# A change to a kernel

A Trainium2 kernel in Tile for eight cores. Each change is traced through the code before it is run; then its result is given, and at the end why.

## The inputs

From the reference program:

~~~python
kernel_name = 'mk_flamingo_gated_d1_seqx_r4_0554d2'
~~~

The reference program's inputs, by name, type and shape, before any split over the cores:

~~~text
x: bfloat16 [8, 256, 256]
ctx_768: bfloat16 [8, 120, 192]
g_xattn: bfloat16 [1]
g_ffn: bfloat16 [1]
L0_xattn_Wq: bfloat16 [256, 512]
L0_xattn_Wk: bfloat16 [192, 512]
L0_xattn_Wv: bfloat16 [192, 512]
L0_xattn_Wout: bfloat16 [512, 256]
L0_xattn_bout: bfloat16 [256]
L0_ffn_gate_w: bfloat16 [256, 8]
L0_ffn_w_gate: bfloat16 [8, 256, 512]
L0_ffn_w_up: bfloat16 [8, 256, 512]
L0_ffn_w_down: bfloat16 [8, 512, 256]
L0_ffn_ws_gate: bfloat16 [256, 512]
L0_ffn_ws_up: bfloat16 [256, 512]
L0_ffn_ws_down: bfloat16 [512, 256]
~~~

## The kernel

This version passes the check below.

~~~python
import concourse.bass as bass
from concourse import mybir
from concourse.libnrt import PhysicalAddress, get_dma_mask_from_physical, logical_to_physical_core_id
from concourse.masks import make_identity
F32 = mybir.dt.float32
BF16 = mybir.dt.bfloat16
ACT = mybir.ActivationFunctionType
ALU = mybir.AluOpType
AX = mybir.AxisListType
HEADS = 8
NCTX = 120
LN_EPS = 1e-5
TOPK_EPS = 1e-20
CAP = 128
def input_shard_spec():
    cores = ("core_a", "core_b", "hbm")
    return {"x": (cores, None, None), "ctx_768": (cores, None, None)}
def kernel(tc, ins, outs):
    nc = tc.nc
    out = outs[0]
    x = ins["x"]
    ctx = ins["ctx_768"]
    from contextlib import ExitStack
    with ExitStack() as es:
        cp = es.enter_context(tc.sbuf_pool(name="const", bufs=1))
        wp = es.enter_context(tc.sbuf_pool(name="work", bufs=1))
        hp = es.enter_context(tc.sbuf_pool(name="hid", bufs=3))
        pp = es.enter_context(tc.psum_pool(name="ps", bufs=6))
        yp = es.enter_context(tc.psum_pool(name="yps", bufs=1))
        def bank(dt=F32):
            n = 512 if dt == F32 else 1024
            return pp.tile([128, n], dt, name="bank", tag="bank")
        xs = cp.tile([128, 2, 256], BF16, name="xs")
        nc.sync.dma_start(out=xs[:], in_=x[0].rearrange("(p t) h -> p t h", t=2))
        cs = cp.tile([NCTX, 192], BF16, name="cs")
        nc.scalar.dma_start(out=cs[:], in_=ctx[0])
        wk = cp.tile([96, 2, 512], BF16, name="wk")
        nc.scalar.dma_start(out=wk[:], in_=ins["L0_xattn_Wk"].rearrange("(p c) n -> p c n", c=2))
        wq = cp.tile([128, 2, 512], BF16, name="wq")
        nc.sync.dma_start(out=wq[:], in_=ins["L0_xattn_Wq"].rearrange("(p c) n -> p c n", c=2))
        nc.scalar.preload_act_table_set("natural_log_exp_and_others")
        wv = cp.tile([96, 2, 512], BF16, name="wv")
        nc.sync.dma_start(out=wv[:], in_=ins["L0_xattn_Wv"].rearrange("(p c) n -> p c n", c=2))
        gx = cp.tile([128, 2], BF16, name="gx")
        nc.sync.dma_start(out=gx[:, 0:1], in_=ins["g_xattn"][:].partition_broadcast(128))
        nc.sync.dma_start(out=gx[:, 1:2], in_=ins["g_ffn"][:].partition_broadcast(128))
        bo = cp.tile([1, 256], BF16, name="bo")
        nc.sync.dma_start(out=bo[:], in_=ins["L0_xattn_bout"][:].unsqueeze(0))
        wo = cp.tile([128, 4, 256], BF16, name="wo")
        nc.sync.dma_start(out=wo[:], in_=ins["L0_xattn_Wout"].rearrange("(k p) n -> p k n", p=128))
        gw = cp.tile([128, 2, 8], BF16, name="gw")
        nc.sync.dma_start(out=gw[:], in_=ins["L0_ffn_gate_w"].rearrange("(p c) e -> p c e", c=2))
        WG, WU, WD = [], [], []
        srcs = [("L0_ffn_ws_gate", "L0_ffn_ws_up", "L0_ffn_ws_down", None)] + [
            ("L0_ffn_w_gate", "L0_ffn_w_up", "L0_ffn_w_down", e) for e in range(8)
        ]
        for i, (g, u, d, e) in enumerate(srcs):
            sel = (lambda n: ins[n] if e is None else ins[n][e])
            tg = cp.tile([128, 2, 512], BF16, name=f"wg{i}")
            nc.sync.dma_start(out=tg[:], in_=sel(g).rearrange("(p c) n -> p c n", c=2))
            tu = cp.tile([128, 2, 512], BF16, name=f"wu{i}")
            nc.sync.dma_start(out=tu[:], in_=sel(u).rearrange("(p c) n -> p c n", c=2))
            td = cp.tile([128, 4, 256], BF16, name=f"wd{i}")
            nc.sync.dma_start(out=td[:], in_=sel(d).rearrange("(p c) n -> p c n", c=4))
            WG.append(tg), WU.append(tu), WD.append(td)
        order = es.enter_context(ExitStack())
        order.enter_context(
            tc.manual_schedule(
                engines={mybir.EngineType.PE, mybir.EngineType.Activation, mybir.EngineType.DVE, mybir.EngineType.Pool}
            )
        )
        ident = cp.tile([128, 128], BF16, name="ident")
        make_identity(nc, ident[:])
        ones = cp.tile([128, 128], BF16, name="ones")
        nc.vector.memset(ones[:], 1.0)
        eps = cp.tile([128, 1], F32, name="eps")
        nc.vector.memset(eps[:], LN_EPS)
        kbd = cp.tile([128, 4, 2, NCTX], BF16, name="kbd")
        nc.vector.memset(kbd[:], 0.0)
        vx = cp.tile([NCTX, 8, 65], BF16, name="vx")
        nc.vector.memset(vx[:, :, 64:65], 1.0)
        upper = cp.tile([128, 128], BF16, name="upper")
        nc.gpsimd.memset(upper[:], 1.0)
        nc.gpsimd.affine_select(
            out=upper[:], in_=upper[:], compare_op=ALU.is_gt, fill=0.0, base=0, pattern=[[1, 128]], channel_multiplier=-1
        )
        ioti = cp.tile([128, 256], mybir.dt.int32, name="ioti")
        nc.gpsimd.iota(ioti[:], pattern=[[1, 256]], base=1, channel_multiplier=0)
        iot = cp.tile([128, 256], BF16, name="iot")
        nc.gpsimd.tensor_copy(iot[:], ioti[:])
        euler = cp.tile([128, 16], F32, name="euler")
        nc.gpsimd.memset(euler[:], 2.718281828459045)
        every = cp.tile([128, 7, 2, 256], BF16, name="every")
        nc.gpsimd.memset(every[:], 0.0)
        po = [yp.tile([128, 512], F32, name=f"po{t}", tag=f"yb{t}") for t in range(2)]
        def warm(n):
            for _ in range(n):
                nc.tensor.matmul(po[1][:, 256:384], ones[:], ones[:], start=True, stop=True, skip_group_check=True)
        warm(24)
        pc = bank(BF16)
        pcv = pc[:96, 0:240].rearrange("p (c n) -> p c n", c=2)
        for c in range(2):
            nc.tensor.transpose(pcv[:, c, :], cs[:, c::2], ident[:NCTX, :NCTX])
        cT = cp.tile([96, 2, NCTX], BF16, name="cT")
        nc.scalar.copy(cT[:], pcv)
        warm(11)
        def stats(srcs, nm):
            st = wp.tile([128, 2, 6], F32, name="st" + nm)
            mv = wp.tile([128, 2, 2], F32, name="mv" + nm)
            for t in range(2):
                nc.vector.bn_stats(out=st[:, t, :], in_=srcs[t])
            for t in range(2):
                nc.vector.bn_aggr(out=mv[:, t, :], in_=st[:, t, :])
            return mv
        def rstd(mv, nm):
            lv = wp.tile([128, 2], F32, name="lv" + nm)
            rs = wp.tile([128, 2], F32, name="rs" + nm)
            nc.scalar.activation(lv[:], mv[:, :, 1], ACT.Ln, bias=eps[:])
            nc.scalar.activation(rs[:], lv[:], ACT.Exp, scale=-0.5)
            return rs
        mv1 = stats([xs[:, t, :] for t in range(2)], "1")
        rs1 = rstd(mv1, "1")
        xn = wp.tile([128, 2, 256], BF16, name="xn")
        for t in range(2):
            nc.vector.tensor_scalar(
                xn[:, t, :], xs[:, t, :], mv1[:, t, 0:1], rs1[:, t : t + 1], ALU.subtract, ALU.mult
            )
        def kcopy(m2, eng):
            pkv = pks[m2][:, 0:240].rearrange("p (m n) -> p m n", m=2)
            eng(kbd[0:64, 2 * m2 : 2 * m2 + 2, 0, :], pkv[0:64])
            eng(kbd[64:128, 2 * m2 : 2 * m2 + 2, 1, :], pkv[64:128])
        def transpose_tokens(src, nm):
            dst = wp.tile([128, 2, 256], BF16, name=nm)
            pss = [bank(BF16), bank(BF16)]
            for t in range(2):
                for c in range(2):
                    nc.tensor.transpose(pss[c][:, t * 128 : (t + 1) * 128], src[:, t, c::2], ident[:])
            nc.vector.tensor_copy(dst[:, 0, :], pss[0][:, 0:256])
            nc.scalar.copy(dst[:, 1, :], pss[1][:, 0:256])
            return dst
        xT = transpose_tokens(xn, "xT")
        pks = [bank(), bank()]
        for m in range(4):
            pkv = pks[m // 2][:, 0:240].rearrange("p (m n) -> p m n", m=2)
            for c in range(2):
                nc.tensor.matmul(pkv[:, m % 2, :], wk[:, c, m * 128 : (m + 1) * 128], cT[:, c, :], start=(c == 0), stop=(c == 1))
        kcopy(0, nc.vector.tensor_copy)
        qT = wp.tile([128, 4, 256], BF16, name="qT")
        pqs = [bank(), bank()]
        for k in range(4):
            for c in range(2):
                nc.tensor.matmul(
                    pqs[k // 2][:, (k % 2) * 256 : (k % 2 + 1) * 256], wq[:, c, k * 128 : (k + 1) * 128], xT[:, c, :],
                    start=(c == 0), stop=(c == 1),
                )
        nc.scalar.mul(qT[:, 0:2, :], pqs[0][:].rearrange("p (m n) -> p m n", m=2), 0.125)
        nc.vector.tensor_scalar(qT[:, 2:4, :], pqs[1][:].rearrange("p (m n) -> p m n", m=2), 0.125, None, ALU.mult)
        kcopy(1, nc.scalar.copy)
        negm = wp.tile([128, 2, 8], BF16, name="negm")
        eT = wp.tile([NCTX, 8, 256], BF16, name="eT")
        att = wp.tile([128, 2, 512], BF16, name="att")
        rsum = wp.tile([128, 2, 8], F32, name="rsum")
        aT = wp.tile([128, 4, 256], BF16, name="aT")
        def maxes(g):
            for t in range(2):
                psim = bank()
                sv = psim[:, 0:480].rearrange("p (h n) -> p h n", h=4)
                for pr in range(2):
                    k = g * 2 + pr
                    nc.tensor.matmul(
                        psim[:, pr * 240 : (pr + 1) * 240],
                        qT[:, k, t * 128 : (t + 1) * 128],
                        kbd[:, k].rearrange("p a n -> p (a n)"),
                        start=True, stop=True,
                    )
                nc.vector.tensor_reduce(out=negm[:, t, g * 4 : g * 4 + 4], in_=sv, axis=AX.X, op=ALU.max, negate=True)
        pst = {}
        def sims(k):
            pst[k] = bank()
            v = pst[k][:].rearrange("p (a n) -> p a n", a=2)
            for a in range(2):
                nc.tensor.matmul(
                    v[:NCTX, a, :], kbd[:, k, a, :], qT[:, k, :], start=(a == 0), stop=False, skip_group_check=True
                )
        def exps(k):
            v = pst[k][:].rearrange("p (a n) -> p a n", a=2)
            for t in range(2):
                for a in range(2):
                    nc.tensor.matmul(
                        v[:NCTX, a, t * 128 : (t + 1) * 128],
                        negm[:, t, 2 * k + a : 2 * k + a + 1].to_broadcast([128, NCTX]),
                        ident[:],
                        start=False, stop=(a == 1 and t == 1), skip_group_check=True,
                    )
            nc.scalar.activation(eT[:, 2 * k : 2 * k + 2, :], v[:NCTX], ACT.Exp)
        pav = {}
        def av(g):
            for t in range(2):
                pav[g, t] = bank()
                pavv = pav[g, t][:, 0:260].rearrange("p (h d) -> p h d", h=4)
                for j in range(4):
                    h = g * 4 + j
                    nc.tensor.matmul(pavv[:, j, :], eT[:, h, t * 128 : (t + 1) * 128], vx[:, h, :], start=True, stop=True)
        def norm(g):
            for t in range(2):
                pavv = pav[g, t][:, 0:260].rearrange("p (h d) -> p h d", h=4)
                r = rsum[:, t, g * 4 : g * 4 + 4]
                nc.vector.reciprocal(r, pavv[:, :, 64])
                nc.vector.scalar_tensor_tensor(
                    att[:, t, g * 256 : (g + 1) * 256].rearrange("p (h d) -> p h d", h=4),
                    pavv[:, :, 0:64], tg2[:, 0:1],
                    r.unsqueeze(2).to_broadcast([128, 4, 64]),
                    ALU.mult, ALU.mult,
                )
        pat = {}
        def att_t(g, t):
            pat[g, t] = bank(BF16)
            ptv = pat[g, t][:, 0:256].rearrange("p (k n) -> p k n", k=2)
            for k in range(2):
                nc.tensor.transpose(ptv[:, k, :], att[:, t, (2 * g + k) * 128 : (2 * g + k + 1) * 128], ident[:])
        def att_copy(g, t, eng):
            eng(aT[:, 2 * g : 2 * g + 2, t * 128 : (t + 1) * 128], pat[g, t][:, 0:256].rearrange("p (k n) -> p k n", k=2))
        def wout(ks, t):
            for k in ks:
                nc.tensor.matmul(
                    po[t][:, 0:256], aT[:, k, t * 128 : (t + 1) * 128], wo[:, k, :],
                    start=False, stop=(k == 3), skip_group_check=True,
                )
        tgc = wp.tile([128, 2], F32, name="tgc")
        tg2 = cp.tile([128, 2], F32, name="tg2")
        tgb = wp.tile([1, 256], BF16, name="tgb")
        nc.vector.tensor_scalar(tgc[:], gx[:], 30.0, -30.0, ALU.min, ALU.max)
        maxes(0)
        nc.scalar.activation(tgc[:], tgc[:], ACT.Exp, scale=2.0)
        pv = bank()
        for c in range(2):
            nc.tensor.matmul(pv[:NCTX, :], cT[:, c, :], wv[:, c, :], start=(c == 0), stop=(c == 1))
        nc.scalar.copy(vx[:, :, 0:64], pv[:NCTX, :].rearrange("p (h d) -> p h d", h=8))
        sims(0)
        sims(1)
        maxes(1)
        exps(0)
        exps(1)
        sims(2)
        sims(3)
        nc.vector.tensor_scalar(tgc[:], tgc[:], 1.0, None, ALU.add)
        nc.vector.reciprocal(tgc[:], tgc[:])
        nc.vector.tensor_scalar(tg2[:], tgc[:], -2.0, 1.0, ALU.mult, ALU.add)
        exps(2)
        exps(3)
        av(0)
        norm(0)
        nc.vector.tensor_scalar(tgb[:], bo[:], tg2[0:1, 0:1], None, ALU.mult)
        pgs = bank()
        for c in range(2):
            nc.tensor.matmul(pgs[:, 0:8], ones[:], gw[:, c, :], start=(c == 0), stop=(c == 1))
        gws = wp.tile([128, 2, 8], F32, name="gws")
        gwc = wp.tile([128, 2, 2, 8], BF16, name="gwc")
        for c in range(2):
            nc.vector.scalar_tensor_tensor(gws[:, c, :], pgs[:, 0:8], -1.0 / 256.0, gw[:, c, :], ALU.mult, ALU.add)
        nc.vector.tensor_copy(gwc[:, 0], gws[:])
        nc.vector.tensor_tensor(gwc[:, 1], gws[:], gwc[:, 0], ALU.subtract)
        for t in range(2):
            nc.tensor.matmul(po[t][:, 0:256], ident[:], xs[:, t, :], start=True, stop=False, skip_group_check=True)
        av(1)
        norm(1)
        for t in range(2):
            att_t(0, t)
            att_copy(0, t, nc.scalar.copy)
        for t in range(2):
            nc.tensor.matmul(po[t][:, 0:256], ones[0:1, :], tgb[:], start=False, stop=False, skip_group_check=True)
        att_t(1, 0)
        att_copy(1, 0, nc.scalar.copy)
        wout((0, 1), 0)
        att_t(1, 1)
        att_copy(1, 1, nc.vector.tensor_copy)
        wout((0, 1), 1)
        for t in range(2):
            wout((2, 3), t)
        h1 = wp.tile([128, 2, 256], BF16, name="h1")
        l1 = wp.tile([128, 2, 256], BF16, name="l1")
        x2 = wp.tile([128, 2, 256], BF16, name="x2")
        wb = bank()
        def warm2(n):
            for _ in range(n):
                nc.tensor.matmul(wb[:, 0:128], ones[:], ones[:], start=True, stop=True)
        warm2(10)
        mv2 = stats([po[t][:, 0:256] for t in range(2)], "2")
        for t in range(2):
            nc.scalar.copy(h1[:, t, :], po[t][:, 0:256])
        rs2 = rstd(mv2, "2")
        nc.vector.tensor_tensor(l1[:, 0, :], po[0][:, 0:256], h1[:, 0, :], ALU.subtract)
        nmr = wp.tile([128, 1], F32, name="nmr")
        nc.vector.scalar_tensor_tensor(nmr[:], mv2[:, 1, 0:1], -1.0, rs2[:, 1:2], ALU.mult, ALU.mult)
        hrs = wp.tile([128, 2], F32, name="hrs")
        nc.gpsimd.tensor_scalar(hrs[:], rs2[:], 0.5, None, ALU.mult)
        nc.vector.tensor_scalar(x2[:, 0, :], po[0][:, 0:256], mv2[:, 0, 0:1], rs2[:, 0:1], ALU.subtract, ALU.mult)
        nc.scalar.activation(x2[:, 1, :], po[1][:, 0:256], ACT.Identity, bias=nmr[:], scale=rs2[:, 1:2])
        nc.vector.tensor_tensor(l1[:, 1, :], po[1][:, 0:256], h1[:, 1, :], ALU.subtract)
        ph = bank(BF16)
        phv = ph[:, 0:512].rearrange("p (c n) -> p c n", c=2)
        for t in range(2):
            for c in range(2):
                nc.tensor.transpose(phv[:, c, t * 128 : (t + 1) * 128], h1[:, t, c::2], ident[:])
        warm2(10)
        h1T = wp.tile([128, 2, 256], BF16, name="h1T")
        nc.scalar.copy(h1T[:], phv)
        junk = wp.tile([128, 1], F32, name="junk")
        nc.scalar.activation(junk[:], h1T[:, 0, 0:1], ACT.Silu)
        x2T = wp.tile([128, 2, 256], BF16, name="x2T")
        pss = [bank(BF16), bank(BF16)]
        for t in range(2):
            for c in range(2):
                nc.tensor.transpose(pss[c][:, t * 128 : (t + 1) * 128], x2[:, t, c::2], ident[:])
        for c in range(2):
            nc.vector.tensor_copy(x2T[:, c, :], pss[c][:, 0:256])
        l1T = wp.tile([128, 2, 256], BF16, name="l1T")
        pl = bank(BF16)
        plv = pl[:, 0:512].rearrange("p (c n) -> p c n", c=2)
        for t in range(2):
            for c in range(2):
                nc.tensor.transpose(plv[:, c, t * 128 : (t + 1) * 128], l1[:, t, c::2], ident[:])
        nc.vector.tensor_copy(l1T[:], plv)
        pr_ = bank()
        prv = pr_[:, 0:16].rearrange("p (t e) -> p t e", t=2)
        ppos = bank()
        gbank, ubank = [bank(), bank()], [bank(), bank()]
        y = yp.tile([128, 2, 256], F32, name="y", tag="yb0")
        yop = yp.tile([128, 512], F32, name="yop", tag="yb1")
        sgs, hids = {}, {}
        def activate(key, b):
            sgs[key] = hp.tile([128, 512], BF16, name="sg", tag="sg")
            nc.scalar.activation(sgs[key][:], gbank[b][:], ACT.Silu)
        def product(key, b):
            hids[key] = hp.tile([128, 512], BF16, name="hd", tag="hd")
            nc.vector.tensor_tensor(hids[key][:], ubank[b][:], sgs[key][:], ALU.mult)
        def shared_product(key, b, half):
            if half == 0:
                hids[key] = hp.tile([128, 512], BF16, name="hd", tag="hd")
            o = slice(half * 256, (half + 1) * 256)
            nc.vector.scalar_tensor_tensor(
                hids[key][:, o], ubank[b][:, o], tg2[:, 1:2], sgs[key][:, o], ALU.mult, ALU.mult
            )
        def shared_mm(half, ps, w):
            for j in range(2):
                for c in range(2):
                    nc.tensor.matmul(
                        ps[:, j * 256 : (j + 1) * 256], w[:, c, half * 2 + j :: 4], x2T[:, c, :], start=(c == 0), stop=(c == 1)
                    )
        shared_mm(0, gbank[0], WG[0])
        activate("s0", 0)
        for t in range(2):
            terms = [(h1T, 0), (h1T, 1), (l1T, 0)]
            for i, (src, part) in enumerate(terms):
                for c in range(2):
                    nc.tensor.matmul(
                        prv[:, t, :], src[:, c, t * 128 : (t + 1) * 128], gwc[:, part, c, :],
                        start=(i == 0 and c == 0), stop=(i == 2 and c == 1),
                    )
        shared_mm(0, ubank[0], WU[0])
        shared_mm(1, gbank[1], WG[0])
        activate("s1", 1)
        shared_mm(1, ubank[1], WU[0])
        for t in range(2):
            nc.tensor.matmul(y[:, t, :], ident[:], h1[:, t, :], start=(t == 0), stop=False, skip_group_check=True)
            nc.tensor.matmul(y[:, t, :], ident[:], l1[:, t, :], start=False, stop=False, skip_group_check=True)
        mx = wp.tile([128, 2, 8], F32, name="mx")
        mr = wp.tile([128, 2, 8], F32, name="mr")
        for t in range(2):
            nc.vector.max(out=mx[:, t, :], in_=prv[:, t, :])
        nc.vector.memset(mx[:, :, 2:8], 3.0e38)
        for t in range(2):
            nc.vector.match_replace(out=mr[:, t, :], in_to_replace=mx[:, t, :], in_values=prv[:, t, :], imm_value=-3.0e38)
        mask = wp.tile([128, 2, 8], BF16, name="mask")
        nc.vector.tensor_tensor(mask[:], mr[:], prv, ALU.not_equal)
        shared_product("s0", 0, 0)
        pposv = ppos[:, 0:16].rearrange("p (t e) -> p t e", t=2)
        nc.tensor.matmul(pposv[:, 0, :], upper[:], mask[:, 0, :], start=True, stop=True)
        nc.tensor.matmul(pposv[:, 1, :], ones[:], mask[:, 0, :], start=True, stop=False)
        nc.tensor.matmul(pposv[:, 1, :], upper[:], mask[:, 1, :], start=False, stop=True)
        for t in range(2):
            nc.tensor.matmul(ppos[0:1, 32:40], ones[:, 0:1], mask[:, t, :], start=(t == 0), stop=(t == 1))
        slot = wp.tile([128, 2, 8], F32, name="slot")
        nc.vector.scalar_tensor_tensor(slot[:], pposv, 1.0, mask[:], ALU.add, ALU.mult)
        G = cp.tile([128, 8, 2, CAP], BF16, name="G")
        def onehot(e):
            for t in range(2):
                nc.vector.tensor_scalar(G[:, e, t, :], iot[:, 0:CAP], slot[:, t, e : e + 1], None, ALU.is_equal)
        cnt = wp.tile([1, 8], mybir.dt.int32, name="cnt")
        nc.vector.tensor_scalar(cnt[:], ppos[0:1, 32:40], float(CAP), 1.0, ALU.min, ALU.max)
        onehot(0)
        shared_product("s0", 0, 1)
        onehot(1)
        shared_product("s1", 1, 0)
        shared_product("s1", 1, 1)
        dl = wp.tile([128, 2, 8], F32, name="dl")
        th = wp.tile([128, 2, 8], F32, name="th")
        nc.vector.tensor_tensor(dl[:], prv, mx[:, :, 0:1].to_broadcast([128, 2, 8]), ALU.subtract)
        for t in range(2):
            nc.scalar.activation(th[:, t, :], dl[:, t, :], ACT.Tanh, scale=hrs[:, t : t + 1])
        pe_ = wp.tile([128, 2, 8], F32, name="pe")
        nc.vector.tensor_scalar(pe_[:], th[:], -1.0, 1.0, ALU.mult, ALU.add)
        nc.vector.reciprocal(pe_[:], pe_[:])
        nc.vector.scalar_tensor_tensor(pe_[:], th[:], 1.0, pe_[:], ALU.add, ALU.mult)
        pm = wp.tile([128, 2, 8], F32, name="pm")
        nc.vector.tensor_tensor(pm[:], pe_[:], mask[:], ALU.mult)
        ss = wp.tile([128, 2, 2], F32, name="ss")
        nc.vector.tensor_reduce(out=ss[:, 0, :], in_=pe_[:], axis=AX.X, op=ALU.add)
        nc.vector.tensor_reduce(out=ss[:, 1, :], in_=pm[:], axis=AX.X, op=ALU.add)
        den = wp.tile([128, 2], F32, name="den")
        nc.vector.scalar_tensor_tensor(den[:], ss[:, 0, :], TOPK_EPS, ss[:, 1, :], ALU.mult, ALU.add)
        rd = wp.tile([128, 2], F32, name="rd")
        nc.vector.reciprocal(rd[:], den[:])
        wt = wp.tile([128, 2, 8], F32, name="wt")
        nc.vector.scalar_tensor_tensor(
            wt[:], pm[:], tg2[:, 1:2], rd[:].unsqueeze(2).to_broadcast([128, 2, 8]), ALU.mult, ALU.mult
        )
        D = cp.tile([128, 8, 2, 128], BF16, name="D")
        for e in range(8):
            for t in range(2):
                (nc.vector if e == 0 else nc.gpsimd).tensor_scalar(D[:, e, t, :], ident[:], wt[:, t, e : e + 1], None, ALU.mult)
        xgp = bank()
        sp = bank()
        xgs, ssb, yos = {}, {}, {}
        def shared_down(half):
            hd = hids[f"s{half}"]
            for j in range(2):
                m = half * 2 + j
                for t in range(2):
                    nc.tensor.matmul(
                        y[:, t, :], hd[:, j * 256 + t * 128 : j * 256 + (t + 1) * 128], WD[0][:, m, :],
                        start=False, stop=False, skip_group_check=True,
                    )
        def load_widths():
            _, ns = nc.values_load_multi_w_load_instructions(
                cnt[0:1, 0:8], engines=[mybir.EngineType.PE], min_val=1, max_val=CAP,
                skip_runtime_bounds_check_because="cnt is clamped to 1 .. CAP when it is written",
            )
            regs = [nc.tensor.shape_register(e) for e in range(8)]
            for e in range(8):
                nc.tensor.move_shape([regs[e]], [[(1, ns[e])]])
            return regs
        def gather(e, dynamic=True):
            for c in range(2):
                for t in range(2):
                    o, r = xgp[:, c * CAP : (c + 1) * CAP], G[:, e, t, :]
                    if dynamic:
                        o, r = o.shape_from_register(widths[e]), r.shape_from_register(widths[e])
                    nc.tensor.matmul(o, x2[:, t, c::2], r, start=(t == 0), stop=(t == 1), skip_group_check=True)
            xgs[e] = hp.tile([128, 2, CAP], BF16, name="xg", tag="xg")
            nc.scalar.copy(xgs[e][:], xgp[:, 0 : 2 * CAP].rearrange("p (c n) -> p c n", c=2))
        def gate_up(e):
            b = e % 2
            for ps, w in ((gbank[b], WG[e + 1]), (ubank[b], WU[e + 1])):
                for m in range(4):
                    for c in range(2):
                        nc.tensor.matmul(
                            ps[:, m * CAP : (m + 1) * CAP].shape_from_register(widths[e]), w[:, c, m::4],
                            xgs[e][:, c, :].shape_from_register(widths[e]),
                            start=(c == 0), stop=(c == 1), skip_group_check=True,
                        )
            activate(e, b)
        def scatter_weights(e):
            for t in range(2):
                nc.tensor.matmul(sp[:CAP, t * 128 : (t + 1) * 128], G[:, e, t, :], D[:, e, t, :], start=True, stop=True)
            ssb[e] = hp.tile([128, 2, 128], BF16, name="ssb", tag="ssb")
            nc.scalar.copy(ssb[e][:CAP], sp[:CAP, 0:256].rearrange("p (t n) -> p t n", t=2))
        def down(e):
            for m in range(4):
                nc.tensor.matmul(
                    yop[:CAP, 0:256], hids[e][:, m * CAP : (m + 1) * CAP], WD[e + 1][:, m, :], start=(m == 0), stop=(m == 3)
                )
            yos[e] = hp.tile([128, 256], BF16, name="yo", tag="yo")
            nc.vector.tensor_copy(yos[e][:CAP], yop[:CAP, 0:256])
        def scatter(e, last=False):
            for t in range(2):
                nc.tensor.matmul(
                    y[:, t, :], ssb[e][:CAP, t, :], yos[e][:CAP, :], start=False, stop=last, skip_group_check=True
                )
        nc.tensor.matmul(xgp[:, 0 : 2 * CAP], ident[:], x2T[:, 0, 0 : 2 * CAP], start=True, stop=True, skip_group_check=True)
        gather(0, dynamic=False)
        widths = load_widths()
        shared_down(0)
        gate_up(0)
        gather(1)
        shared_down(1)
        for e in range(8):
            product(e, e % 2)
            if e + 2 < 8:
                onehot(e + 2)
            if e + 1 < 8:
                gate_up(e + 1)
            scatter_weights(e)
            if e + 2 < 8:
                gather(e + 2)
            down(e)
            if e:
                scatter(e - 1)
        scatter(7, last=True)
        order.close()
        ob = wp.tile([128, 2, 256], BF16, name="ob")
        with tc.collective(replica_groups=[list(range(8))], shared_outs=[every[:]], sems=2) as cc:
            for t in range(2):
                (nc.vector.tensor_copy if t else nc.scalar.copy)(ob[:, t, :], y[:, t, :])
            for arm in tc.SwitchCoreId([mybir.EngineType.Pool], n=128):
                rank = arm.logical % 8
                base = arm.logical - rank
                root = logical_to_physical_core_id(base, arm.node_id_4)
                if rank:
                    dst = PhysicalAddress.from_phys(root, node_id=arm.node_id_4)
                    for t in range(2):
                        cc.remote_dma(
                            every[:, rank - 1, t, :], ob[:, t, :], remote_sem=cc.sems[t],
                            pid=dst.pnc, routing_id=dst.rid,
                            dma_engine_mask=get_dma_mask_from_physical(arm.pa.phys, root),
                        )
                else:
                    inc = 0
                    for r in range(1, 8):
                        src = logical_to_physical_core_id(base + r, arm.node_id_4)
                        inc += bin(get_dma_mask_from_physical(src, root)).count("1")
                    cc.wait_entry_barrier(synchronizes=[every[:]])
                    for t in range(2):
                        cc.wait_inc(cc.sems[t], inc, acquire=[every[:, :, t, :]])
        ov = out.rearrange("r (p t) h -> p r t h", t=2)
        for t in range(2):
            nc.sync.dma_start(out=ov[:, 0, t, :], in_=ob[:, t, :])
            nc.scalar.dma_start(out=ov[:, 1:8, t, :], in_=every[:, :, t, :])
~~~

## The check

Each version is built for the chip and then run in the instruction-level simulator with its race detector on. The run must end, and the outputs must be finite and agree with the reference within bounds. A version can fail by a data race, a semaphore race, a deadlock, NaN or inf, wrong values, a read of memory that it has not written, or a refusal by the build. The simulator fills memory that was never written with NaN and refuses most reads of bytes that still belong to an earlier tile. Tile gives a tile its slot at its first write; tiles of one tag take their slots in the order in which the code first writes them, while other ready work may be reordered; a deadlock over slots is found when the kernel is built. The race detector takes semaphore waits and drains, with what follows from them, as order. Queue order serves between TensorE's matmuls and transposes, except in the row-tile case below; on another engine it does not order a compute instruction's write after an earlier compute instruction's read, whatever the distance. It also counts as data races, when nothing orders them, two engines on one PSUM bank and 32-partition quadrant, reads included; two matmuls from different row tiles of one tiling mode into one bank and quadrant; and two Pool instructions in which different Q7 cores both read or both write the same 16 partitions, the cores being counted from each operand's start partition. A wait on an engine's compute instruction covers its earlier compute instructions. Most reads of SBUF or PSUM bytes last written under another tensor's name are refused, padding included.

## Change 1, to the kernel above

~~~diff
--- before.py
+++ after.py
@@ -289,24 +289,26 @@
         for t in range(2):
             nc.scalar.copy(h1[:, t, :], po[t][:, 0:256])
         rs2 = rstd(mv2, "2")
-        nc.vector.tensor_tensor(l1[:, 0, :], po[0][:, 0:256], h1[:, 0, :], ALU.subtract)
+        for t in range(2):
+            nc.vector.tensor_tensor(l1[:, t, :], po[t][:, 0:256], h1[:, t, :], ALU.subtract)
         nmr = wp.tile([128, 1], F32, name="nmr")
         nc.vector.scalar_tensor_tensor(nmr[:], mv2[:, 1, 0:1], -1.0, rs2[:, 1:2], ALU.mult, ALU.mult)
         hrs = wp.tile([128, 2], F32, name="hrs")
         nc.gpsimd.tensor_scalar(hrs[:], rs2[:], 0.5, None, ALU.mult)
         nc.vector.tensor_scalar(x2[:, 0, :], po[0][:, 0:256], mv2[:, 0, 0:1], rs2[:, 0:1], ALU.subtract, ALU.mult)
         nc.scalar.activation(x2[:, 1, :], po[1][:, 0:256], ACT.Identity, bias=nmr[:], scale=rs2[:, 1:2])
-        nc.vector.tensor_tensor(l1[:, 1, :], po[1][:, 0:256], h1[:, 1, :], ALU.subtract)
-        ph = bank(BF16)
-        phv = ph[:, 0:512].rearrange("p (c n) -> p c n", c=2)
-        for t in range(2):
-            for c in range(2):
-                nc.tensor.transpose(phv[:, c, t * 128 : (t + 1) * 128], h1[:, t, c::2], ident[:])
-        warm2(10)
-        h1T = wp.tile([128, 2, 256], BF16, name="h1T")
+        def transposed(src, nm):
+            ps = bank(BF16)
+            v = ps[:, 0:512].rearrange("p (c n) -> p c n", c=2)
+            for t in range(2):
+                for c in range(2):
+                    nc.tensor.transpose(v[:, c, t * 128 : (t + 1) * 128], src[:, t, c::2], ident[:])
+            return wp.tile([128, 2, 256], BF16, name=nm), v
+        h1T, phv = transposed(h1, "h1T")
+        l1T, plv = transposed(l1, "l1T")
+        warm2(4)
+        nc.vector.tensor_copy(l1T[:], plv)
         nc.scalar.copy(h1T[:], phv)
-        junk = wp.tile([128, 1], F32, name="junk")
-        nc.scalar.activation(junk[:], h1T[:, 0, 0:1], ACT.Silu)
         x2T = wp.tile([128, 2, 256], BF16, name="x2T")
         pss = [bank(BF16), bank(BF16)]
         for t in range(2):
@@ -314,13 +316,8 @@
                 nc.tensor.transpose(pss[c][:, t * 128 : (t + 1) * 128], x2[:, t, c::2], ident[:])
         for c in range(2):
             nc.vector.tensor_copy(x2T[:, c, :], pss[c][:, 0:256])
-        l1T = wp.tile([128, 2, 256], BF16, name="l1T")
-        pl = bank(BF16)
-        plv = pl[:, 0:512].rearrange("p (c n) -> p c n", c=2)
-        for t in range(2):
-            for c in range(2):
-                nc.tensor.transpose(plv[:, c, t * 128 : (t + 1) * 128], l1[:, t, c::2], ident[:])
-        nc.vector.tensor_copy(l1T[:], plv)
+        junk = wp.tile([128, 1], F32, name="junk")
+        nc.scalar.activation(junk[:], h1T[:, 0, 0:1], ACT.Silu)
         pr_ = bank()
         prv = pr_[:, 0:16].rearrange("p (t e) -> p t e", t=2)
         ppos = bank()
@@ -347,8 +344,6 @@
                     nc.tensor.matmul(
                         ps[:, j * 256 : (j + 1) * 256], w[:, c, half * 2 + j :: 4], x2T[:, c, :], start=(c == 0), stop=(c == 1)
                     )
-        shared_mm(0, gbank[0], WG[0])
-        activate("s0", 0)
         for t in range(2):
             terms = [(h1T, 0), (h1T, 1), (l1T, 0)]
             for i, (src, part) in enumerate(terms):
@@ -357,13 +352,9 @@
                         prv[:, t, :], src[:, c, t * 128 : (t + 1) * 128], gwc[:, part, c, :],
                         start=(i == 0 and c == 0), stop=(i == 2 and c == 1),
                     )
+        shared_mm(0, gbank[0], WG[0])
+        activate("s0", 0)
         shared_mm(0, ubank[0], WU[0])
-        shared_mm(1, gbank[1], WG[0])
-        activate("s1", 1)
-        shared_mm(1, ubank[1], WU[0])
-        for t in range(2):
-            nc.tensor.matmul(y[:, t, :], ident[:], h1[:, t, :], start=(t == 0), stop=False, skip_group_check=True)
-            nc.tensor.matmul(y[:, t, :], ident[:], l1[:, t, :], start=False, stop=False, skip_group_check=True)
         mx = wp.tile([128, 2, 8], F32, name="mx")
         mr = wp.tile([128, 2, 8], F32, name="mr")
         for t in range(2):
@@ -373,7 +364,8 @@
             nc.vector.match_replace(out=mr[:, t, :], in_to_replace=mx[:, t, :], in_values=prv[:, t, :], imm_value=-3.0e38)
         mask = wp.tile([128, 2, 8], BF16, name="mask")
         nc.vector.tensor_tensor(mask[:], mr[:], prv, ALU.not_equal)
-        shared_product("s0", 0, 0)
+        dl = wp.tile([128, 2, 8], F32, name="dl")
+        nc.vector.tensor_tensor(dl[:], prv, mx[:, :, 0:1].to_broadcast([128, 2, 8]), ALU.subtract)
         pposv = ppos[:, 0:16].rearrange("p (t e) -> p t e", t=2)
         nc.tensor.matmul(pposv[:, 0, :], upper[:], mask[:, 0, :], start=True, stop=True)
         nc.tensor.matmul(pposv[:, 1, :], ones[:], mask[:, 0, :], start=True, stop=False)
@@ -382,28 +374,33 @@
             nc.tensor.matmul(ppos[0:1, 32:40], ones[:, 0:1], mask[:, t, :], start=(t == 0), stop=(t == 1))
         slot = wp.tile([128, 2, 8], F32, name="slot")
         nc.vector.scalar_tensor_tensor(slot[:], pposv, 1.0, mask[:], ALU.add, ALU.mult)
+        cnt = wp.tile([1, 8], mybir.dt.int32, name="cnt")
+        nc.vector.tensor_scalar(cnt[:], ppos[0:1, 32:40], float(CAP), 1.0, ALU.min, ALU.max)
         G = cp.tile([128, 8, 2, CAP], BF16, name="G")
         def onehot(e):
             for t in range(2):
                 nc.vector.tensor_scalar(G[:, e, t, :], iot[:, 0:CAP], slot[:, t, e : e + 1], None, ALU.is_equal)
-        cnt = wp.tile([1, 8], mybir.dt.int32, name="cnt")
-        nc.vector.tensor_scalar(cnt[:], ppos[0:1, 32:40], float(CAP), 1.0, ALU.min, ALU.max)
         onehot(0)
-        shared_product("s0", 0, 1)
+        shared_mm(1, gbank[1], WG[0])
+        activate("s1", 1)
+        shared_mm(1, ubank[1], WU[0])
+        for half in range(2):
+            shared_product("s0", 0, half)
         onehot(1)
-        shared_product("s1", 1, 0)
-        shared_product("s1", 1, 1)
-        dl = wp.tile([128, 2, 8], F32, name="dl")
+        for half in range(2):
+            shared_product("s1", 1, half)
         th = wp.tile([128, 2, 8], F32, name="th")
-        nc.vector.tensor_tensor(dl[:], prv, mx[:, :, 0:1].to_broadcast([128, 2, 8]), ALU.subtract)
         for t in range(2):
             nc.scalar.activation(th[:, t, :], dl[:, t, :], ACT.Tanh, scale=hrs[:, t : t + 1])
+        pn = wp.tile([128, 2, 8], F32, name="pn")
+        pd = wp.tile([128, 2, 8], F32, name="pd")
         pe_ = wp.tile([128, 2, 8], F32, name="pe")
-        nc.vector.tensor_scalar(pe_[:], th[:], -1.0, 1.0, ALU.mult, ALU.add)
-        nc.vector.reciprocal(pe_[:], pe_[:])
-        nc.vector.scalar_tensor_tensor(pe_[:], th[:], 1.0, pe_[:], ALU.add, ALU.mult)
+        nc.gpsimd.tensor_scalar(pn[:], th[:], 1.0, None, ALU.add)
+        nc.gpsimd.tensor_scalar(pd[:], th[:], -1.0, 1.0, ALU.mult, ALU.add)
+        nc.gpsimd.tensor_tensor(pe_[:], pn[:], pd[:], ALU.divide)
         pm = wp.tile([128, 2, 8], F32, name="pm")
-        nc.vector.tensor_tensor(pm[:], pe_[:], mask[:], ALU.mult)
+        nc.gpsimd.tensor_tensor(pm[:], pe_[:], mask[:], ALU.mult)
+        onehot(2)
         ss = wp.tile([128, 2, 2], F32, name="ss")
         nc.vector.tensor_reduce(out=ss[:, 0, :], in_=pe_[:], axis=AX.X, op=ALU.add)
         nc.vector.tensor_reduce(out=ss[:, 1, :], in_=pm[:], axis=AX.X, op=ALU.add)
@@ -418,7 +415,7 @@
         D = cp.tile([128, 8, 2, 128], BF16, name="D")
         for e in range(8):
             for t in range(2):
-                (nc.vector if e == 0 else nc.gpsimd).tensor_scalar(D[:, e, t, :], ident[:], wt[:, t, e : e + 1], None, ALU.mult)
+                nc.gpsimd.tensor_scalar(D[:, e, t, :], ident[:], wt[:, t, e : e + 1], None, ALU.mult)
         xgp = bank()
         sp = bank()
         xgs, ssb, yos = {}, {}, {}
@@ -437,8 +434,8 @@
                 skip_runtime_bounds_check_because="cnt is clamped to 1 .. CAP when it is written",
             )
             regs = [nc.tensor.shape_register(e) for e in range(8)]
-            for e in range(8):
-                nc.tensor.move_shape([regs[e]], [[(1, ns[e])]])
+            for e in range(0, 8, 4):
+                nc.tensor.move_shape(regs[e : e + 4], [[(1, n)] for n in ns[e : e + 4]])
             return regs
         def gather(e, dynamic=True):
             for c in range(2):
@@ -480,22 +477,30 @@
         nc.tensor.matmul(xgp[:, 0 : 2 * CAP], ident[:], x2T[:, 0, 0 : 2 * CAP], start=True, stop=True, skip_group_check=True)
         gather(0, dynamic=False)
         widths = load_widths()
+        for t in range(2):
+            nc.tensor.matmul(y[:, t, :], ident[:], h1[:, t, :], start=(t == 0), stop=False, skip_group_check=True)
+            nc.tensor.matmul(y[:, t, :], ident[:], l1[:, t, :], start=False, stop=False, skip_group_check=True)
         shared_down(0)
-        gate_up(0)
-        gather(1)
-        shared_down(1)
-        for e in range(8):
-            product(e, e % 2)
-            if e + 2 < 8:
-                onehot(e + 2)
-            if e + 1 < 8:
-                gate_up(e + 1)
-            scatter_weights(e)
-            if e + 2 < 8:
-                gather(e + 2)
-            down(e)
-            if e:
-                scatter(e - 1)
+        for i in range(8):
+            gate_up(i)
+            if i + 1 < 8:
+                gather(i + 1)
+            if i == 0:
+                shared_down(1)
+            if i + 3 < 8:
+                onehot(i + 3)
+            if i >= 1:
+                down(i - 1)
+            if i >= 2:
+                scatter_weights(i - 2)
+            if i >= 3:
+                scatter(i - 3)
+            product(i, i % 2)
+        scatter_weights(6)
+        scatter(5)
+        scatter_weights(7)
+        down(7)
+        scatter(6)
         scatter(7, last=True)
         order.close()
         ob = wp.tile([128, 2, 256], BF16, name="ob")
~~~

### Trace

1. The diff, hunk by hunk.
 - `l1` is now computed for both `t` before `nmr`. It reads `po[0]` and `po[1]`.
 - `transposed` makes one `bank(BF16)` each for `h1` and `l1`. `warm2(10)` becomes `warm2(4)`. The `l1T` copy comes before `h1T`, and `junk` moves after the `x2T` copies.
 - The router matmuls into `prv` precede `shared_mm(0, gbank[0], ...)`. The half-1 shared matmuls move after `onehot(0)`, and the four `y` seed matmuls move after `load_widths()`.
 - `dl` moves up to just after `mask`, and `cnt` moves ahead of `G`. The shared products are regrouped.
 - `pn`, `pd`, `pe_` and `pm` run on GpSimd, and `onehot(2)` comes early. All of `D` is on GpSimd.
 - `move_shape` takes four registers per call.
 - The expert loop becomes a pipeline over tags `xg`, `sg`, `hd`, `ssb`, `yo` (3 slots each), with `yop`, `sp` and `xgp`.

2. `l1` and the `po` readers. `l1[:, 1, :]` reads `po[1]` and `h1[:, 1, :]`, and the latter is written by the ACT copy issued before `rstd`. The ACT `x2[:, 1, :]` also reads `po[1]`, so could VectorE and ScalarE meet in one bank? The Trainium skill's PSUM page counts read against read as a collision. Here `nmr` follows both `l1` instructions on VectorE and the activation takes `bias=nmr[:]`. Waiting on `nmr` covers the earlier VectorE instructions. `x2[:, 0, :]` reads only `po[0]`, which is another bank.

3. Transposes. The PE order is `warm2(10)`, `h1` into bank A, `l1` into bank B, `warm2(4)`, then `x2` into two more. Each transpose tile uses bf16 columns 0..511 of 1024, which is 1 KiB of a bank. `src[:, t, c::2]` is 128 columns. VectorE copies `plv` and ScalarE copies `phv`, in different banks. `l1` on VectorE precedes the `l1T` copy, so PE's wait on `l1` is met before VectorE waits on PE. `h1T` is written before `junk` reads it.

4. Six `bank` slots: does the new first-write order close a cycle? The order is `wb`, A, B, `pss[0]`, `pss[1]`, `pr_`, `gbank[0]`, `ubank[0]`, `ppos`, `gbank[1]`, `ubank[1]`, `xgp`, `sp`. The first six fill the slots.
 - `wb` ends at `warm2(4)`, A at the `h1T` copy, B at `l1T`, and the `pss` pair at `x2T`. None of those copies waits on a later matmul, so `gbank[0]`, `ubank[0]`, `ppos`, `gbank[1]` and `ubank[1]` take those five slots.
 - The six live tiles are then `pr_`, `gbank[0]`, `ubank[0]`, `ppos`, `gbank[1]`, `ubank[1]`. `xgp` needs `pr_`, whose last reader is now `dl`, ahead of `slot`. `sp` needs `ppos`, last read by `cnt`.
 - Both readers are issued on VectorE before anything that needs `xgp`. No wait points backwards.

5. Router waits. PE issues `prv`, `shared_mm(0)` gate and up, then the `ppos` matmuls that wait for `mask`. VectorE reaches `mask` through `max`, `memset` and `match_replace`, all needing only `prv`. Then `slot` and `cnt` wait for `ppos`. The `shared_mm(1)` matmuls follow on PE and wait for nothing on VectorE beyond slots. `shared_product("s0", ...)` needs `activate("s0", 0)`, already issued. `dl` reads `mx[:, :, 0:1]`, which the memset of columns 2:8 leaves alone.

6. GpSimd arithmetic. `pn`, `pd`, `pe_` and `pm` read `th`, written by ScalarE in SBUF, and `mask`, in SBUF as well. No operand is in PSUM, which the PSUM page forbids for this engine. Every operand starts at partition 0 and spans 128, so each Q7 core keeps its own 16 partitions, and Tile tracks the data dependencies. Could `pd` be zero? `dl` is at most 0 and `hrs` is positive, so `th` lies in [-1, 0] and `pd` in [1, 2]. `pn / pd` equals the old product up to rounding. On `ALU.divide` for a GpSimd `tensor_tensor` the Trainium skill does not say; fp32 operands of equal shape are all the printed lines ask of it.

7. `move_shape`. `regs[0:4]` with four lists `[(1, n)]`, then `regs[4:8]`: both arguments already were lists of one. Eight registers receive the eight counts in the same order. The builder's limit on list length is not printed, so nothing can be charged to it.

8. The `y` seed. `y` has tag `yb0`, shared with `po[0]`, whose last reads are `l1` and `x2`, long before. The `t == 0` matmul with `start=True` clears the whole bank's bits. The `t == 1` one overwrites with bits clear, and everything after accumulates. `shared_down(0)` follows the seed. `h1` and `l1` are in `wp` with distinct names, so they still hold their data. `yop` in `yb1` is first written in `down(0)`, after `po[1]` is done.

9. The pipeline by hand.
 - i=0: `gate_up(0)`, `gather(1)`, `shared_down(1)`, `onehot(3)`, `product(0)`. `hd` holds s0, s1 and 0.
 - i=1: `gate_up(1)`, `gather(2)` reading `G[:, 2]` from the early `onehot(2)`, `onehot(4)`, `down(0)`, `product(1)`; s0 is already released by `shared_down(0)`.
 - i=2: `gather(3)` uses `onehot(3)` from i=0; `down(1)`, `scatter_weights(0)`.
 - i=4: `gate_up(4)` overwrites bank pair 0, last read by `product(2)` at the end of i=2. `down(3)` writes `yos[3]`; `yos[0]` was freed by `scatter(0)` in i=3, so 1, 2 and 3 are live, exactly three. `scatter_weights(2)` writes `ssb[2]` beside `ssb[1]`. `scatter(1)` has both operands, and `onehot(7)` is the last.
 - i=7: `gate_up(7)`, `down(6)`, `scatter_weights(5)`, `scatter(4)`, `product(7)`.
 - Tail: `scatter_weights(6)`, `scatter(5)`, `scatter_weights(7)`, `down(7)`, `scatter(6)`, `scatter(7, last=True)`. `ssb` peaks at two live. Every expert 0..7 is weighted, downed and scattered once.

10. Cross-engine cycle in that loop? In trip i VectorE issues `onehot`, the `yo` copy of i-1, then `product(i)`. PE's `down(i-1)` needs `product(i-1)`, earlier on VectorE, while `gate_up(i)` needs `product(i-2)`. ScalarE issues Silu i, `xg` i+1, `ssb` i-2, matching PE's order. `scatter_weights(0)` needs `D`, on GpSimd after `wt`, which precedes the loop on VectorE. No cycle.

11. Unwritten columns? `gather(0, dynamic=False)` and the identity matmul fill `xgp` columns 0..255. `gbank` and `ubank` are filled over 512 columns by `shared_mm` for both halves before `gate_up(0)` and `gate_up(1)`. Columns past a width therefore hold finite older values, and `G` is zero for those slots, so `ssb` rows there are zero.

12. Weighing. The riskiest new accesses are the reuse of `pr_`'s slot by `xgp`, closed by `dl` standing before `slot`, and the three `yo` slots, closed by `scatter(i - 3)` in every trip from i=3 on. The list form of `move_shape` and the GpSimd divide stay unstated by any page. The forecast is that the version passes.

Verdict before the run: it passes the check (chance of passing: 80 in 100).

### Result

The version was refused by the build.

~~~text
AssertionError: tensor_tensor on nc.gpsimd: divide with in0 dt.float32, in1 dt.float32 and out dt.float32 has no Pool-engine datapath: with a floating-point out the Pool engine runs only pow, or add, subtract and mult on floating-point inputs (neuron-cc: NCC_IBIR766 "the Pool engine only supports pow/add/subtract/mult for float TensorTensor", or NCC_IXCG966 / NCC_IXCG083 when in0 is a 32- or 64-bit integer); use nc.vector.tensor_tensor
~~~

## Trying a fix

The message refuses a `tensor_tensor` on `nc.gpsimd` with `divide`, both inputs and the output `dt.float32`: the Pool engine has no datapath for it and offers floating-point `pow`, `add`, `subtract` and `mult` only. `nc.gpsimd.tensor_tensor(pe_[:], pn[:], pd[:], ALU.divide)` is that instruction, since `pn`, `pd` and `pe_` are all F32 tiles. The change set it off by replacing the VectorE reciprocal and product with this line. A repair has to form the quotient `pn / pd` from supported operations. A VectorE reciprocal of `pd` in place, followed by a GpSimd `mult`, keeps the rest of the moved arithmetic on GpSimd and uses the reciprocal form of the passing kernel. The neighbouring GpSimd `tensor_tensor` into `pm` is already a `mult`, and no other printed line divides.

~~~diff
--- before.py
+++ after.py
@@ -398,5 +398,6 @@
         nc.gpsimd.tensor_scalar(pn[:], th[:], 1.0, None, ALU.add)
         nc.gpsimd.tensor_scalar(pd[:], th[:], -1.0, 1.0, ALU.mult, ALU.add)
-        nc.gpsimd.tensor_tensor(pe_[:], pn[:], pd[:], ALU.divide)
+        nc.vector.reciprocal(pd[:], pd[:])
+        nc.gpsimd.tensor_tensor(pe_[:], pn[:], pd[:], ALU.mult)
         pm = wp.tile([128, 2, 8], F32, name="pm")
         nc.gpsimd.tensor_tensor(pm[:], pe_[:], mask[:], ALU.mult)
~~~

The GpSimd product is now a supported floating-point `mult`, and `pd` lies in [1, 2], so its reciprocal is finite. The new wait runs from ScalarE's `th` through GpSimd's `pd` to VectorE and back; `dl` and both `s1` products stand earlier on VectorE, so no cycle forms. The refusal may have hidden a second one, most plausibly over the four-register `move_shape` lists, but the remaining pipeline traces cleanly. Chance of passing: 82 in 100.

The patched version passed the check.

The run confirms that the patched version builds and passes the check, the four-register `move_shape` lists included; it was not run on a chip. The patch cures the fault for the check. It gives up a quotient formed wholly on GpSimd: VectorE takes the reciprocal between two GpSimd steps, so `onehot(2)`, next on VectorE, now stands behind the wait for `pd`. No run tested the change's other hunks alone.

## Why change 1 failed

The rule that decides comes from the message: an operation that an engine accepts in one form need not exist there for a given operator and dtype, and the build refuses it whatever the data dependencies and slots are. Before the change the quotient was taken on VectorE, by `nc.vector.reciprocal(pe_[:], pe_[:])` and a `scalar_tensor_tensor` with `ALU.add, ALU.mult`, so the rule was never met.

On a chip. The build refuses this version, so no program exists and nothing reaches a chip.

The trace in hindsight. Step 6 went wrong. It reached the guilty line, then closed it with "fp32 operands of equal shape are all the printed lines ask of it." It tested memory, partitions, the range of `pd` and the algebra, but assumed that the engine has the operation. Step 12 left the divide open and still forecast a pass. Before the run, the diff showed a VectorE reciprocal and multiply replaced by a GpSimd `ALU.divide` on fp32. `divide` appears nowhere in the kernel before the change, so no passing line vouched for it there.

Step 3 overstates one width: the two `x2` transpose tiles use bf16 columns 0..255, not 0..511, which does not matter to the result. Step 4's slot order holds on recount, since Tile gives a tile its slot at its first write. Step 9's `yo` and `ssb` counts hold on recount. The patched version keeps the `move_shape` lists that steps 7 and 12 left open, and passes with them.

To carry over. When a change moves an arithmetic step to GpSimd, check the ALU operation itself with its dtypes, as well as memory and partitions: by this message a floating-point Pool `tensor_tensor` has pow, add, subtract and mult, but no divide.
